# A change to a kernel

A Trainium2 kernel in raw Bass. Each change is traced through the code before it is run; then its result is given, and at the end why.

## The inputs

From the reference program:

~~~python
kernel_name = 'mk_flamingo_gated_d2_seqx_r8_5a8bd6'
~~~

The reference program's inputs, by name, type and shape:

~~~text
x: float32 [2, 512, 128]
ctx_512: float32 [2, 77, 64]
g_xattn: float32 [2]
g_ffn: float32 [2]
L0_xattn_Wq: float32 [128, 1024]
L0_xattn_Wk: float32 [64, 1024]
L0_xattn_Wv: float32 [64, 1024]
L0_xattn_Wo: float32 [1024, 128]
L0_xattn_bo: float32 [128]
L0_ffn_w_gate: float32 [512, 128]
L0_ffn_w_up: float32 [512, 128]
L0_ffn_w_down: float32 [128, 512]
L1_xattn_ln1_g: float32 [128]
L1_xattn_ln1_b: float32 [128]
L1_xattn_ln2_g: float32 [128]
L1_xattn_ln2_b: float32 [128]
L1_xattn_a1_wq: float32 [16, 128, 32]
L1_xattn_a1_wk: float32 [16, 128, 32]
L1_xattn_a1_wv: float32 [16, 128, 32]
L1_xattn_a1_li1_w: float32 [512, 128]
L1_xattn_a1_li1_b: float32 [128]
L1_xattn_a1_lnx_g: float32 [128]
L1_xattn_a1_lnx_b: float32 [128]
L1_xattn_a1_lny_g: float32 [128]
L1_xattn_a1_lny_b: float32 [128]
L1_xattn_a1_ln3_g: float32 [128]
L1_xattn_a1_ln3_b: float32 [128]
L1_xattn_a1_li2_w: float32 [128, 512]
L1_xattn_a1_li2_b: float32 [512]
L1_xattn_a1_li3_w: float32 [512, 128]
L1_xattn_a1_li3_b: float32 [128]
L1_xattn_a2_wq: float32 [16, 128, 32]
L1_xattn_a2_wk: float32 [16, 64, 32]
L1_xattn_a2_wv: float32 [16, 64, 32]
L1_xattn_a2_li1_w: float32 [512, 128]
L1_xattn_a2_li1_b: float32 [128]
L1_xattn_a2_lnx_g: float32 [128]
L1_xattn_a2_lnx_b: float32 [128]
L1_xattn_a2_lny_g: float32 [64]
L1_xattn_a2_lny_b: float32 [64]
L1_xattn_a2_ln3_g: float32 [128]
L1_xattn_a2_ln3_b: float32 [128]
L1_xattn_a2_li2_w: float32 [128, 512]
L1_xattn_a2_li2_b: float32 [512]
L1_xattn_a2_li3_w: float32 [512, 128]
L1_xattn_a2_li3_b: float32 [128]
L1_ffn_Wr: float32 [8, 128]
L1_ffn_W1: float32 [8, 128, 512]
L1_ffn_b1: float32 [8, 512]
L1_ffn_W2: float32 [8, 512, 128]
L1_ffn_b2: float32 [8, 128]
~~~

## The kernel

This version passes the check below. Parts that the changes do not touch are left out, as marked.

~~~python
from contextlib import ExitStack
import numpy as np
import concourse.bass as bass
import concourse.mybir as mybir
from concourse.alu_op_type import AluOpType as ALU
F32 = mybir.dt.float32
F32R = mybir.dt.float32r
BF16 = mybir.dt.bfloat16
ACT = mybir.ActivationFunctionType
AX = mybir.AxisListType
P = 128
NB = 2
NT = 4
TOK = NT * P
M = 77
CD = 64
H = 16
HS = 80
NCH = H * HS // P
HID = 512
NF = HID // P
D0 = 64
D1 = 32
HG = P // D1
NG = H // HG
NSTEP = NG * NB
EPS = 1e-5
MAGIC = 1.5 * 2.0 ** 23
PT_SLOTS = 6
ROWS = ["bo", "ln1_g", "ln1_b", "a1_li1_b", "a1_li3_b", "ln2_g", "ln2_b", "a2_li1_b", "a2_li3_b", "b2"]
COLS = ["a1_lnx_g", "a1_lnx_b", "a1_lny_g", "a1_lny_b", "a1_ln3_g", "a1_ln3_b", "a1_li2_b",
        "a2_lnx_g", "a2_lnx_b", "a2_lny_g", "a2_lny_b", "a2_ln3_g", "a2_ln3_b", "a2_li2_b", "f1_b1"]
COL_WIDTH = {c: NF if c in ("a1_li2_b", "a2_li2_b", "f1_b1") else 1 for c in COLS}
COL_AT = {c: sum(COL_WIDTH[x] for x in COLS[:n]) for n, c in enumerate(COLS)}
NCOL = sum(COL_WIDTH.values())
NROW = len(ROWS) * P + 4
LN_SITES = ["x", "f0", "outer", "ln1", "a1", "a1f", "ln2", "a2", "a2f", "f1"]
LN_TRANSPOSED = ["x", "a1", "a1f", "a2", "a2f", "f1"]
FFNS = ["a1f", "a2f", "f1"]
CROSS = ["l0", "a2"]
def build(nc, x, ctx_in, w64, w128, wf0, wa1, wa2, wa2kv, wf1, rows, cols, out):
    with ExitStack() as st:
        def sb(name, shape, dt=F32):
            return st.enter_context(nc.sbuf_tensor(name, shape, dt))
        def sem(name):
            return st.enter_context(nc.semaphore(name))
# ... lines 47 to 50 left out
        x1 = sb("x1", [P, NB, NT, P])
        xb = sb("xb", [P, NB, NT, P])
        xo = sb("xo", [P, NB, NT, P])
# ... lines 54 to 62 left out
        FK = at["FK"].rearrange("p (b n) -> p b n", b=NB)
        FV = at["FV"].rearrange("p (b n) -> p b n", b=NB)
        VO = at["VO"].rearrange("p (b k c) -> p b k c", b=NB, k=NCH)
# ... lines 66 to 68 left out
        PT = arena[:, 0:PT_SLOTS * NT * TOK].rearrange("p (s j n) -> p s j n", s=PT_SLOTS, j=NT)
# ... lines 70 to 73 left out
        V = early[:, :].rearrange("p (t n) -> p t n", t=NB * NT)
# ... lines 75 to 87 left out
        wf1_sb = sb("wf1_sb", [P, 2 * HID + 8])
        rows_sb = sb("rows_sb", [P, NROW])
        cols_sb = sb("cols_sb", [P, NCOL])
        halves = {k: sb(k, [P, TOK], F32R) for k in ("qh", "ql", "kh", "kl")}
        Qs = sb("Qs", [P, 2, HG, TOK], F32R)
        Ks = sb("Ks", [P, 2, HG, TOK], F32R)
        ident = sb("ident", [P, P])
        identb = sb("identb", [P, P], BF16)
        ones = sb("ones", [P, P])
# ... lines 97 to 111 left out
        hmx, hinv = sb("hmx", [P, NB, NT]), sb("hinv", [P, NB, NT])
        nmx, den, rden = sb("nmx", [P, 4, 8]), sb("den", [P, 4, 8]), sb("rden", [P, 4, 8])
        nm1, den1 = sb("nm1", [P, 8, NT]), sb("den1", [P, 8, NT])
        rd1 = sb("rd1", [P, HG, NT])
        rdx = xn[:, 0, :, :].rearrange("p t (h d) -> p t h d", d=D1)
        RT = xn[:, 1, :, :].rearrange("p t n -> p (t n)")
        lg, le = sb("lg", [P, NB, NT, 8]), sb("le", [P, NB, NT, 8])
        lmx, lsum, pg = sb("lmx", [P, NB, NT]), sb("lsum", [P, NB, NT]), sb("pg", [P, NB, NT])
        ps = st.enter_context(nc.psum_tensor("ps", [P, 8, TOK], F32))
        BANKS = {"S0": (0, 2), "S1": (2, 4), "T0": (4, 5), "T1": (5, 6), "A": (6, 7), "B": (7, 8)}
        def bank(res, k=0):
            return ps[:, BANKS[res][0] + k, :]
        def pair(res):
            return ps[:, BANKS[res][0]:BANKS[res][1], :]
        def bank16(res):
            return bank(res).bitcast(BF16)
# ... lines 128 to 151 left out
        f0_done = sem("f0_done")
        hi_ready = sem("hi_ready")
        lo_ready = sem("lo_ready")
        stack_q, stack_k = sem("stack_q"), sem("stack_k")
        V_act, V_dve = sem("V_act"), sem("V_dve")
        nm1_ready, exp1_done, masked = sem("nm1_ready"), sem("exp1_done"), sem("masked")
        pt_act, pt_dve, pv1_done = sem("pt_act"), sem("pt_dve"), sem("pv1_done")
        rd1_ready, rdx_ready, RT_ready, OT_ready = (sem("rd1_ready"), sem("rdx_ready"), sem("RT_ready"),
                                                    sem("OT_ready"))
        gelu_done = sem("gelu_done")
        logits_ready, lexp_done = sem("logits_ready"), sem("lexp_done")
        out_ready, stored = sem("out_ready"), sem("stored")
# ... lines 164 to 166 left out
        where, filled_when, read_when = {}, {}, {}
        def claim(pe, res, key, read_by=None, filled_by=None):
            if res in last:
                pe.wait_ge(*last[res])
            if read_by is None:
                frees[res] += 1
                read_by = (bank_free[res], frees[res])
            if filled_by is None:
                fulls[res] += 1
                filled_by = (bank_full[res], fulls[res])
            where[key], filled_when[key], read_when[key], last[res] = res, filled_by, read_by, read_by
        def filled(ins, key):
            return ins.then_inc(filled_when[key][0], 1)
        def await_bank(eng, key):
            eng.wait_ge(*filled_when[key])
            return where[key]
        def release(ins, key):
            return ins.then_inc(read_when[key][0], 1)
        def nth(site, b):
            return LN_SITES.index(site) * NB + b + 1
        def nthT(site, b):
            return LN_TRANSPOSED.index(site) * NB + b + 1
        def col(name, k=0, n=P):
            return cols_sb[0:n, COL_AT[name] + k:COL_AT[name] + k + 1]
        def row(name):
            n = ROWS.index(name) * P
            return rows_sb[:, n:n + P]
        def row4(name):
            return row(name).unsqueeze(1).to_broadcast([P, NT, P])
        def out_bank(site, b):
            return "AB"[(b + (site == "li1")) % 2]
        FOLD = {
# ... lines 199 to 207 left out
        def proj_groups(site):
            n = FOLD[site]["n"]
            return [range(k, min(k + 3, n)) for k in range(0, n, 3)]
        def fold_groups(site):
            return [(p, ks) for p in range(FOLD[site]["per"]) for ks in proj_groups(site)]
        VO_GROUPS = [range(k, min(k + 4, NCH)) for k in range(0, NCH, 4)]
        n_proj = {s: len(proj_groups(s)) for s in CROSS}
        n_fold = {s: len(fold_groups(s)) for s in CROSS}
        def proj_before(site, kv):
            return sum(2 * n_proj[s] for s in CROSS[:CROSS.index(site)]) + kv * n_proj[site]
        def fold_before(site, kv):
            return sum(2 * n_fold[s] for s in CROSS[:CROSS.index(site)]) + kv * n_fold[site]
        FFN_W = {
# ... lines 221 to 224 left out
        NU = NB * NT * 2
        PIECES = [[(0, 0), (0, 1), (0, 2), (0, 3)], [(1, 1), (1, 2), (1, 3)], [(2, 2), (3, 2), (2, 3), (3, 3)]]
        NHB = NB * H
        def head(n):
            k = n // HG
            return k, k % NB, k // NB, n % HG
        @block.tensor
        def _(pe):
            def transposes(key, res, src, n, width=P, parts=P):
                for t in range(n):
                    m = pe.transpose(bank(res)[0:width, t * parts:(t + 1) * parts], src(t), ident[0:parts, 0:parts])
                filled(m, key)
            def ln_transposes(site, b):
                pe.wait_ge(xn_ready, nth(site, b))
                res = "AB"[b]
                claim(pe, res, ("ln", site, b), read_by=(ynT_ready, b + 1) if site == "a1" else
                      (xnT_ready, nthT(site, b)))
                transposes(("ln", site, b), res, lambda t: xn[:, b, t, :], NT)
            def ctx_transposes(name, src):
                claim(pe, "T0", name, read_by=(ctxT_ready, 1 + (name == "ctxnT")))
                for b in range(NB):
                    m = pe.transpose(bank("T0")[0:CD, b * M:(b + 1) * M], src[:, b, :], ident[0:M, 0:M])
                filled(m, name)
# ... lines 248 to 334 left out
            def ffn_down(site, b):
                w2 = FFN_W[site][1]
                pe.wait_ge(gelu_done, FFNS.index(site) * NB + b + 1)
                res = out_bank(site, b)
                claim(pe, res, ("out", site, b))
                for t in range(NT):
                    for k in range(NF):
                        m = pe.matmul(bank(res)[:, t * P:(t + 1) * P], hid[:, b, k, t * P:(t + 1) * P],
                                      w2[:, k * P:(k + 1) * P], start=(k == 0), stop=(k == NF - 1))
                filled(m, ("out", site, b))
# ... lines 345 to 394 left out
            ln_transposes("a1", 0)
            ln_transposes("a1", 1)
            pe.wait_ge(loaded["wa1"], 16)
            def project(k, which):
                b, g = k % NB, k // NB
                if which == "q":
                    pe.wait_ge(xnT_ready, nthT("a1", b))
                else:
                    pe.wait_ge(ynT_ready, b + 1)
                w, src = (wa1_sb[:, 0, :], xnT) if which == "q" else (wa1_sb[:, 1, :], ynT)
                claim(pe, "B", (which, k), read_by=(lo_ready, 2 * k + 1 + (which == "k")))
                filled(pe.matmul(bank("B"), w[:, g * P:(g + 1) * P], src[:, b, :], start=True, stop=True),
                       (which, k))
            def scores(n, u):
                k, b, g, j = head(n)
                res = f"S{u}"
                claim(pe, res, ("s1", n, u), read_by=(exp1_done, NT * n + 2 * u + 2))
                for q in range(2):
                    i = 2 * u + q
                    m = pe.matmul(bank(res, q), Qs[:, k % 2, j, i * P:(i + 1) * P], Ks[:, k % 2, j, :],
                                  start=True, stop=True)
                filled(m, ("s1", n, u))
            def p_transposes(n, piece):
                res = f"T{(3 * n + piece) % 2}"
                blocks = PIECES[piece]
                pe.wait_ge(masked, NT * n + max(i for i, _ in blocks) + 1)
                claim(pe, res, ("p1", n, piece),
                      read_by=((pt_dve, 2 * n + 1), (pt_act, n + 1), (pt_dve, 2 * n + 2))[piece])
                transposes(("p1", n, piece), res,
                           lambda q: pring[:, n % 2, blocks[q][0], blocks[q][1] * P:(blocks[q][1] + 1) * P],
                           len(blocks))
            def values(k):
                b, g = k % NB, k // NB
                n1 = HG * (k + 1)
                pe.wait_ge(pt_act, n1)
                pe.wait_ge(pt_dve, 2 * n1)
                claim(pe, "A", ("o1", k), read_by=(OT_ready, k + 1), filled_by=(pv1_done, k + 1))
                for jb in reversed(range(NT)):
                    width = (jb + 1) * P
                    for h in range(HG):
                        slot = (HG * k + h) % PT_SLOTS
                        m = pe.matmul(bank("A")[h * D1:(h + 1) * D1, 0:width],
                                      V[:, b * NT + jb, (g * HG + h) * D1:(g * HG + h + 1) * D1],
                                      PT[:, slot, jb, 0:width], start=(jb == NT - 1), stop=(jb == 0))
                filled(m, ("o1", k))
                pe.wait_ge(rdx_ready, k + 1)
                claim(pe, "B", ("rt", k), read_by=(RT_ready, k + 1))
                transposes(("rt", k), "B", lambda t: rdx[:, t, :, :].rearrange("p h d -> p (h d)"), NT)
            project(0, "q")
            project(0, "k")
            for t in range(NB * NT):
                b = t // NT
                pe.wait_ge(ynT_ready, b + 1)
                claim(pe, f"T{t % 2}", ("v", t), read_by=((V_act, V_dve)[t % 2], t // 2 + 1))
                filled(pe.matmul(bank(f"T{t % 2}"), ynT[:, b, t % NT * P:(t % NT + 1) * P], wa1_sb[:, 2, :],
                                 start=True, stop=True), ("v", t))
            for n in range(NHB + 2):
                if n < NHB:
                    k = n // HG
                    if n % HG == 0:
                        pe.wait_ge(stack_q, 16 * 16 * (k + 1))
                        pe.wait_ge(stack_k, 16 * 16 * (k + 1))
                    scores(n, 0)
                if n >= 2 and (n - 2) % HG == HG - 1:
                    if n - 2 == HG - 1:
                        pe.wait_ge(V_act, NB * NT // 2)
                        pe.wait_ge(V_dve, NB * NT // 2)
                    values((n - 2) // HG)
                if 1 <= n <= NHB:
                    p_transposes(n - 1, 0)
                    p_transposes(n - 1, 1)
                if n < NHB:
                    scores(n, 1)
                if 1 <= n <= NHB:
                    p_transposes(n - 1, 2)
                if n < NHB and k + 1 < NSTEP and n % HG < 2:
                    project(k + 1, "qk"[n % HG])
            def li1(b):
                pe.wait_ge(OT_ready, NSTEP - 1 + b)
                res = out_bank("li1", b)
                claim(pe, res, ("out", "li1", b))
                for t in range(NT):
                    for g in range(NG):
                        m = pe.matmul(bank(res)[:, t * P:(t + 1) * P], hid[:, b, g, t * P:(t + 1) * P],
                                      wa1_sb[:, 3, g * P:(g + 1) * P], start=(g == 0), stop=(g == NG - 1))
                filled(m, ("out", "li1", b))
# ... lines 481 to 511 left out
        def _(sp):
            sp.dma_start(ctx_sb[:, :, :], ctx_in).then_inc(loaded["ctx"], 16)
            sp.dma_start(r[:, :, :, :], x).then_inc(loaded["x"], 16)
            sp.dma_start(early[0:CD, 2048:4096], w64).then_inc(loaded["w64"], 16)
            sp.dma_start(early[:, 0:2048], w128).then_inc(loaded["w128"], 16)
            sp.dma_start(rows_sb[:, :], rows.to_broadcast([P, NROW])).then_inc(loaded["rows"], 16)
            sp.dma_start(cols_sb[:, :], cols).then_inc(loaded["cols"], 16)
            sp.dma_start(wf0_sb, wf0).then_inc(loaded["wf0"], 16)
            sp.dma_start(wa1_sb[:, :, :], wa1).then_inc(loaded["wa1"], 16)
            sp.dma_start(wa2kv_sb[:, :, :], wa2kv).then_inc(loaded["wa2kv"], 16)
            sp.dma_start(wa2_sb[:, :, :], wa2).then_inc(loaded["wa2"], 16)
            sp.dma_start(wf1_sb[:, :], wf1).then_inc(loaded["wf1"], 16)
            for k in range(NSTEP):
                for name, stack, halves_of, done in (("q", Qs, "hhll", stack_q), ("k", Ks, "hlhl", stack_k)):
                    sp.wait_ge(lo_ready, 2 * k + (1 if name == "q" else 2))
                    if k >= 2 and name == "q":
                        await_bank(sp, ("s1", HG * (k - 1) - 1, 1))
                    for j in range(HG):
                        for c in range(4):
                            src = halves[name + halves_of[c]]
                            sp.dma_start(stack[c * D1:(c + 1) * D1, k % 2, j, :].bitcast(F32),
                                         src[j * D1:(j + 1) * D1, :].bitcast(F32)).then_inc(done, 16)
            for b in range(NB):
                sp.wait_ge(out_ready, b + 1)
                sp.dma_start(out[:, b, :, :], xo[:, b, :, :]).then_inc(stored, 16)
            sp.wait_ge(stored, 16 * NB)
        @block.gpsimd
        def _(pool):
            pool.memset(ident[:, :], 0.0).then_inc(pool_step, 1)
            pool.memset(ones[:, :], 1.0).then_inc(pool_consts, 1)
            pool.memset(minus_half[:, :], -0.5).then_inc(pool_consts, 1)
            pool.wait_ge(pool_step, 1)
            pool.affine_select(out=ident[:, :], in_=ident[:, :], compare_op=ALU.not_equal, fill=1.0, base=0,
                               pattern=[[-1, P]], channel_multiplier=1).then_inc(pool_consts, 1)
            pool.wait_ge(pool_consts, 3)
            pool.tensor_copy(identb[:, :], ident[:, :]).then_inc(pool_consts, 2)
            def zero_pads():
                for f in (FK, FV):
                    for b in range(NB):
                        pads = f[:, b, :].rearrange("p (h s) -> p h s", s=HS)[:, :, M:HS]
                        pool.memset(pads, 0.0).then_inc(pads_zero, 1)
                for s in range(2):
                    pads = Pc[:, s, :].rearrange("p (h s) -> p h s", s=HS)[:, :, M:HS]
                    pool.memset(pads, 0.0).then_inc(pads_zero, 1)
            def power(site):
                for b in range(NB):
                    pool.wait_ge(var_ready, nth(site, b))
                    pool.tensor_tensor(rstd[:, b, :], var[:, b, :], minus_half[:, :], ALU.pow).then_inc(rstd_ready, 1)
            zero_pads()
            power("x")
            pool.wait_ge(cvar_ready, 1)
            pool.tensor_tensor(crstd[:, :], cvar[:, :], minus_half[0:M, 0:NB], ALU.pow).then_inc(crstd_ready, 1)
            for site in ("f0", "outer", "ln1", "a1"):
                power(site)
            def repeat_sums(k):
                pool.wait_ge(rd1_ready, k + 1)
                pool.tensor_copy(rdx[:, :, :, :],
                                 rd1[:, :, :].rearrange("p h t -> p t h").unsqueeze(3)
                                 .to_broadcast([P, NT, HG, D1])).then_inc(rdx_ready, 1)
            for n in range(NHB):
                for i in range(NT):
                    pool.wait_ge(exp1_done, NT * n + i + 1)
                    blk = pring[:, n % 2, i, i * P:(i + 1) * P]
                    pool.affine_select(out=blk, in_=blk, compare_op=ALU.is_gt, fill=0.0, base=0,
                                       pattern=[[1, P]], channel_multiplier=-1).then_inc(masked, 1)
                if n and n % HG == 0:
                    repeat_sums(n // HG - 1)
            repeat_sums(NSTEP - 1)
            pool.wait_ge(pv1_done, NSTEP)
            zero_pads()
            for site in ("a1f", "ln2", "a2", "a2f", "f1"):
                power(site)
        @block.scalar
        def _(act):
            steps = [0]
            def settle(ins):
                steps[0] += 1
                ins.then_inc(act_step, 1)
                act.wait_ge(act_step, steps[0])
            def ln_evac(site, b, names=None, dst=None, last=True):
                key = ("ln", site, b)
                res = await_bank(act, key)
                dst = xnT if dst is None else dst
                if names:
                    ins = act.activation(dst[:, b, :], bank(res), ACT.Identity, bias=col(names[1]),
                                         scale=col(names[0]))
                else:
                    ins = act.activation(dst[:, b, :], bank(res), ACT.Copy)
                if last:
                    release(ins, key)
                else:
                    ins.then_inc(xnT_ready, 1)
            def fold(site):
                f = FOLD[site]
                for kv in range(2):
                    for n, ks in enumerate(proj_groups(site)):
                        key = ("proj", site, kv, n)
                        res = await_bank(act, key)
                        if kv == 1 and n == 0:
                            await_bank(act, ("fold", site, 0, n_fold[site] - 1))
                        ins = act.activation(pr[:, ks[0]:ks[-1] + 1, :].rearrange("p k n -> p (k n)"),
                                             bank(res)[:, 0:len(ks) * NB * M], ACT.Copy)
                        release(ins, key)
            def cross(site):
# ... lines 616 to 618 left out
                for i in range(NU + 1):
# ... lines 620 to 629 left out
                    if i >= 1:
# ... lines 631 to 634 left out
                        key = ("pt", site, j, "T0")
                        await_bank(act, key)
                        c0 = j % 2 * 5 + 2
                        ins = act.activation(PTc[:, j // 2 % 2, c0:c0 + 3, :].rearrange("p k n -> p (k n)"),
                                             bank("T0")[:, 0:3 * P], ACT.Copy)
                        release(ins, key)
            def gelu(site, b):
                for k in range(NF):
                    key = ("up", site, b, k // 2)
                    res = await_bank(act, key)
                    ins = act.activation(hid[:, b, k, :], bank(res, k % 2), ACT.Gelu, bias=col(FFN_W[site][2], k))
                    if k % 2:
                        release(ins, key)
            act.wait_ge(loaded["rows"], 16)
            act.activation(tg[:, :], rows_sb[:, len(ROWS) * P:NROW], ACT.Tanh).then_inc(gates_ready, 1)
            await_bank(act, "ctxT")
            release(act.activation(ctxT[:, :], bank("T0")[0:CD, 0:NB * M], ACT.Copy), "ctxT")
            ln_evac("x", 0)
# ... lines 653 to 655 left out
            for b in range(NB):
                await_bank(act, ("xq", b))
                release(act.activation(xqT[:, b, :], bank16("T0")[:, 0:TOK], ACT.Copy),
                        ("xq", b))
            for n in range(NB * NT + 2):
                if n < NB * NT:
                    b, t = n // NT, n % NT
                    act.wait_ge(dg_ready, b + 1)
                    res = await_bank(act, ("gu", n))
                    if n >= 2:
                        act.wait_ge(hround_ready, n - 1)
                    act.activation(sg[:, n % 2, :], bank(res, 0), ACT.Silu,
                                   scale=dg[:, b, t:t + 1]).then_inc(silu_ready, 1)
                if 1 <= n <= NB * NT:
                    j = n - 1
                    act.wait_ge(hround_ready, j + 1)
                    if j >= 2:
                        await_bank(act, ("hq", j - 2))
                    act.activation(hqb[:, j % 2, :], hq_f[:, j % 2, :], ACT.Copy, bias=-MAGIC).then_inc(hq_ready, 1)
            for b in range(NB):
                ln_evac("a1", b, ("a1_lnx_g", "a1_lnx_b"), last=False)
                ln_evac("a1", b, ("a1_lny_g", "a1_lny_b"), dst=ynT)
            def high_half(k, which):
                if k:
                    act.wait_ge(stack_q if which == "q" else stack_k, 16 * 16 * k)
                await_bank(act, (which, k))
                act.activation(halves[which + "h"][:, :], bank("B"), ACT.Copy,
                               scale=float(D1) ** -0.5 if which == "q" else 1.0).then_inc(hi_ready, 1)
            def sums_across(k):
                await_bank(act, ("rt", k))
                release(act.activation(RT[:, :], bank("B"), ACT.Copy), ("rt", k))
            high_half(0, "q")
            high_half(0, "k")
            for t in range(NB * NT):
                if t % 2 == 0:
                    key = ("v", t)
                    res = await_bank(act, key)
                    release(act.activation(V[:, t, :], bank(res), ACT.Copy), key)
            for n in range(NHB + 1):
                for u in range(2):
                    if n < NHB:
                        act.wait_ge(nm1_ready, 2 * n + u + 1)
                        res = where[("s1", n, u)]
                        for q in range(2):
                            i = 2 * u + q
                            ins = act.activation(pring[:, n % 2, i, :], bank(res, q), ACT.Exp,
                                                 bias=nm1[:, n % 8, i:i + 1], accum_out=den1[:, n % 8, i:i + 1])
                            ins.then_inc(exp1_done, 1)
                    if u == 0 and n >= 1:
                        key = ("p1", n - 1, 1)
                        res = await_bank(act, key)
                        if n - 1 >= PT_SLOTS:
                            act.wait_ge(pv1_done, (n - 1 - PT_SLOTS) // HG + 1)
                        ins = act.activation(PT[:, (n - 1) % PT_SLOTS, 1:NT, P:2 * P],
                                             bank(res)[:, 0:3 * P].rearrange("p (j n) -> p j n", j=3), ACT.Copy)
                        release(ins, key)
                k = n // HG
                if n > HG and n % HG == 1:
                    sums_across(k - 1)
                if n < NHB and k + 1 < NSTEP and n % HG < 2:
                    high_half(k + 1, "qk"[n % HG])
            sums_across(NSTEP - 1)
            await_bank(act, "ctxnT")
            release(act.activation(ctxnT[:, :], bank("T0")[0:CD, 0:NB * M], ACT.Identity,
                                   bias=col("a2_lny_b", n=CD), scale=col("a2_lny_g", n=CD)),
# ... lines 721 to 742 left out
        def _(dve):
            steps = [0]
            def did(ins):
                steps[0] += 1
                ins.then_inc(dve_step, 1)
                return ins
            freed = []
            def read_out(ins, key):
                freed.append(read_when[key])
                release(ins, key)
            def settle():
                dve.wait_ge(dve_step, steps[0])
                while freed:
                    dve.wait_ge(*freed.pop(0))
            def ln_stats(site, b, src):
                for t in range(NT):
                    did(dve.bn_stats(stats[:, b, t, :], src[:, b, t, :]))
                settle()
                for t in range(NT):
                    did(dve.bn_aggr(mv[:, b, t, :], stats[:, b, t, :]))
                settle()
                dve.tensor_scalar(var[:, b, :], mv[:, b, :, 1], EPS, None, ALU.add).then_inc(var_ready, 1)
# ... lines 765 to 780 left out
            def ln(site, src, affine=None, dst=None):
                for b in range(NB):
                    ln_stats(site, b, src)
                for b in range(NB):
                    ln_norm(site, b, src, affine, dst)
# ... lines 786 to 795 left out
                            ins = dve.tensor_scalar(dst, src[:, :, b, :], f["scale"] if kv == 0 else 1.0, None,
                                                    ALU.mult)
# ... lines 798 to 833 left out
            def out4(site, b):
                key = ("out", site, b)
                return bank(await_bank(dve, key)).rearrange("p (t n) -> p t n", t=NT), key
# ... lines 837 to 899 left out
            for n in range(NB * NT + 1):
                if n < NB * NT:
                    b, t = n // NT, n % NT
                    h = hh_[:, n % 2, :]
                    await_bank(dve, ("gu", n))
                    dve.wait_ge(silu_ready, n + 1)
                    res = where[("gu", n)]
# ... lines 907 to 923 left out
                if n >= 1:
                    j = n - 1
                    if j >= 2:
                        dve.wait_ge(f0_done, j - 1)
                    res = await_bank(dve, ("hq", j))
                    release(dve.tensor_copy(hqT[:, j % 2, :], bank16(res)[:, 0:HID]), ("hq", j))
            for b in range(NB):
# ... lines 931 to 942 left out
            ln("outer", r)
            ln("ln1", xn, ("ln1_g", "ln1_b"), x1)
            ln("a1", x1)
            def low_half(k, which):
                scale = float(D1) ** -0.5 if which == "q" else 1.0
                dve.wait_ge(hi_ready, 2 * k + (1 if which == "q" else 2))
                if k:
                    dve.wait_ge(stack_q if which == "q" else stack_k, 16 * 16 * k)
                await_bank(dve, (which, k))
                ins = dve.scalar_tensor_tensor(halves[which + "l"][:, :], bank("B"), scale,
                                               halves[which + "h"][:, :].bitcast(F32), ALU.mult, ALU.subtract)
                release(ins, (which, k))
            low_half(0, "q")
            low_half(0, "k")
            for t in range(NB * NT):
                if t % 2:
                    key = ("v", t)
                    res = await_bank(dve, key)
                    release(dve.tensor_copy(V[:, t, :], bank(res)), key)
            for b in range(NB):
                did(dve.tensor_tensor(xb[:, b, :, :], x1[:, b, :, :], row4("a1_li1_b"), ALU.add))
            def pt_copy(n, piece):
                key = ("p1", n, piece)
                res = await_bank(dve, key)
                if n >= PT_SLOTS:
                    dve.wait_ge(pv1_done, (n - PT_SLOTS) // HG + 1)
                slot = n % PT_SLOTS
                if piece == 0:
                    dst, src = PT[:, slot, :, 0:P], bank(res).rearrange("p (j n) -> p j n", j=NT)
                else:
                    dst, src = PT[:, slot, 2:4, 2 * P:4 * P], bank(res).rearrange("p (j n) -> p j n", j=2)
                release(dve.tensor_copy(dst, src), key)
            def normalise(k):
                b, g = k % NB, k // NB
                dve.wait_ge(RT_ready, k + 1)
                await_bank(dve, ("o1", k))
                release(dve.tensor_tensor(hid[:, b, g, :], bank("A"), RT[:, :], ALU.mult),
                        ("o1", k))
            for n in range(NHB + 1):
                for u in range(2):
                    if n < NHB:
                        res = await_bank(dve, ("s1", n, u))
                        dve.tensor_reduce(nm1[:, n % 8, 2 * u:2 * u + 2], pair(res), AX.X, ALU.max,
                                          negate=True).then_inc(nm1_ready, 1)
                    if n >= 1:
                        pt_copy(n - 1, 2 * u)
                k = n // HG
                if n >= 1 and n % HG == 0:
                    dve.wait_ge(exp1_done, NT * n)
                    j0 = HG * (k - 1) % 8
                    dve.reciprocal(rd1[:, :, :], den1[:, j0:j0 + HG, :]).then_inc(rd1_ready, 1)
                if n > HG and n % HG == 1:
                    normalise(k - 1)
                if n < NHB and k + 1 < NSTEP and n % HG < 2:
                    low_half(k + 1, "qk"[n % HG])
            normalise(NSTEP - 1)
            for b in (0, 1):
                src, key = out4("li1", b)
                read_out((dve.tensor_tensor(xo[:, b, :, :], src, xb[:, b, :, :], ALU.add)), key)
# ... lines 1002 to 1040 left out
            for b in range(NB):
                await_bank(dve, ("logits", b))
                src = bank("T0")[:, 0:NT * 8].rearrange("p (t e) -> p t e", e=8)
                did(dve.tensor_reduce(lmx[:, b, :], src, AX.X, ALU.max))
# ... lines 1045 to 1065 left out
def kernel(**inp):
# ... lines 1067 to 1069 left out
    E = 7
    def chunks(w):
        return w.reshape(-1, P, w.shape[1]).transpose(1, 0, 2)
    def heads(w):
        return w.transpose(1, 0, 2).reshape(w.shape[1], -1)
    def tall(v):
        v = v if v.size % P == 0 else np.concatenate([v, np.zeros(P - v.size, v.dtype)])
        return v.reshape(-1, P).T
# ... lines 1078 to 1103 left out
    for name, v in data.items():
        arrays["in_" + name] = np.ascontiguousarray(v)
        args[name] = nc.dram_tensor("in_" + name, v.shape, mybir.dt.from_np(v.dtype), kind="ExternalInput").ap()
    args["out"] = nc.dram_tensor("out_0", (P, NB, NT, P), F32, kind="ExternalOutput").ap()
# ... lines 1108 to 1111 left out
~~~

## The check

Each version is built for the chip and then run in the instruction-level simulator with its race detector on. The run must end, and the outputs must be finite and agree with the reference within bounds. A version can fail by a data race, a semaphore race, a deadlock, NaN or inf, wrong values, a read of memory that it has not written, or a refusal by the build. The simulator fills memory that was never written with NaN and refuses most reads of bytes that still belong to an earlier tile.

## Change 1, to the kernel above

~~~diff
--- before.py
+++ after.py
@@ -88,9 +88,11 @@
         wf1_sb = sb("wf1_sb", [P, 2 * HID + 8])
         rows_sb = sb("rows_sb", [P, NROW])
         cols_sb = sb("cols_sb", [P, NCOL])
-        halves = {k: sb(k, [P, TOK], F32R) for k in ("qh", "ql", "kh", "kl")}
-        Qs = sb("Qs", [P, 2, HG, TOK], F32R)
-        Ks = sb("Ks", [P, 2, HG, TOK], F32R)
+        halves = {k: sb(k, [P, NB, TOK], F32R) for k in ("qh", "ql")}
+        for k, place in (("kh", xo), ("kl", xb)):
+            halves[k] = place[:, :, :, :].rearrange("p b t n -> p b (t n)").bitcast(F32R)
+        Qs = sb("Qs", [P, HG, NB, TOK], F32R)
+        Ks = sb("Ks", [P, HG, NB, TOK], F32R)
         ident = sb("ident", [P, P])
         identb = sb("identb", [P, P], BF16)
         ones = sb("ones", [P, P])
@@ -112,7 +114,6 @@
         hmx, hinv = sb("hmx", [P, NB, NT]), sb("hinv", [P, NB, NT])
         nmx, den, rden = sb("nmx", [P, 4, 8]), sb("den", [P, 4, 8]), sb("rden", [P, 4, 8])
         nm1, den1 = sb("nm1", [P, 8, NT]), sb("den1", [P, 8, NT])
-        rd1 = sb("rd1", [P, HG, NT])
         rdx = xn[:, 0, :, :].rearrange("p t (h d) -> p t h d", d=D1)
         RT = xn[:, 1, :, :].rearrange("p t n -> p (t n)")
         lg, le = sb("lg", [P, NB, NT, 8]), sb("le", [P, NB, NT, 8])
@@ -156,8 +157,7 @@
         V_act, V_dve = sem("V_act"), sem("V_dve")
         nm1_ready, exp1_done, masked = sem("nm1_ready"), sem("exp1_done"), sem("masked")
         pt_act, pt_dve, pv1_done = sem("pt_act"), sem("pt_dve"), sem("pv1_done")
-        rd1_ready, rdx_ready, RT_ready, OT_ready = (sem("rd1_ready"), sem("rdx_ready"), sem("RT_ready"),
-                                                    sem("OT_ready"))
+        rdx_ready, RT_ready, OT_ready = sem("rdx_ready"), sem("RT_ready"), sem("OT_ready")
         gelu_done = sem("gelu_done")
         logits_ready, lexp_done = sem("logits_ready"), sem("lexp_done")
         out_ready, stored = sem("out_ready"), sem("stored")
@@ -225,6 +225,11 @@
         NU = NB * NT * 2
         PIECES = [[(0, 0), (0, 1), (0, 2), (0, 3)], [(1, 1), (1, 2), (1, 3)], [(2, 2), (3, 2), (2, 3), (3, 3)]]
         NHB = NB * H
+        def projection(m):
+            return "qqkk"[m % 4], m % 2, m // 4
+        def halves_free(eng, m):
+            if m >= 4:
+                eng.wait_ge(stack_q if projection(m)[0] == "q" else stack_k, 16 * 4 * HG * (m // 4))
         def head(n):
             k = n // HG
             return k, k % NB, k // NB, n % HG
@@ -395,80 +400,95 @@
             ln_transposes("a1", 0)
             ln_transposes("a1", 1)
             pe.wait_ge(loaded["wa1"], 16)
-            def project(k, which):
-                b, g = k % NB, k // NB
+            def project(m):
+                which, b, g = projection(m)
                 if which == "q":
                     pe.wait_ge(xnT_ready, nthT("a1", b))
                 else:
                     pe.wait_ge(ynT_ready, b + 1)
                 w, src = (wa1_sb[:, 0, :], xnT) if which == "q" else (wa1_sb[:, 1, :], ynT)
-                claim(pe, "B", (which, k), read_by=(lo_ready, 2 * k + 1 + (which == "k")))
-                filled(pe.matmul(bank("B"), w[:, g * P:(g + 1) * P], src[:, b, :], start=True, stop=True),
-                       (which, k))
+                res = ("B", "A", "S0", "S1")[m] if m < 4 else "B"
+                claim(pe, res, ("qk", m), read_by=(lo_ready, m + 1))
+                filled(pe.matmul(bank(res), w[:, g * P:(g + 1) * P], src[:, b, :], start=True, stop=True), ("qk", m))
             def scores(n, u):
                 k, b, g, j = head(n)
                 res = f"S{u}"
                 claim(pe, res, ("s1", n, u), read_by=(exp1_done, NT * n + 2 * u + 2))
                 for q in range(2):
                     i = 2 * u + q
-                    m = pe.matmul(bank(res, q), Qs[:, k % 2, j, i * P:(i + 1) * P], Ks[:, k % 2, j, :],
+                    m = pe.matmul(bank(res, q), Qs[:, j, b, i * P:(i + 1) * P], Ks[:, j, b, :],
                                   start=True, stop=True)
                 filled(m, ("s1", n, u))
+            turn = [0]
+            def next_T():
+                turn[0] += 1
+                return f"T{turn[0] % 2}"
             def p_transposes(n, piece):
-                res = f"T{(3 * n + piece) % 2}"
+                res = next_T()
                 blocks = PIECES[piece]
                 pe.wait_ge(masked, NT * n + max(i for i, _ in blocks) + 1)
                 claim(pe, res, ("p1", n, piece),
-                      read_by=((pt_dve, 2 * n + 1), (pt_act, n + 1), (pt_dve, 2 * n + 2))[piece])
+                      read_by=((pt_act, n + 1), (pt_dve, 2 * n + 1), (pt_dve, 2 * n + 2))[piece])
                 transposes(("p1", n, piece), res,
                            lambda q: pring[:, n % 2, blocks[q][0], blocks[q][1] * P:(blocks[q][1] + 1) * P],
                            len(blocks))
-            def values(k):
+            def values(k, key_blocks):
                 b, g = k % NB, k // NB
-                n1 = HG * (k + 1)
-                pe.wait_ge(pt_act, n1)
-                pe.wait_ge(pt_dve, 2 * n1)
-                claim(pe, "A", ("o1", k), read_by=(OT_ready, k + 1), filled_by=(pv1_done, k + 1))
-                for jb in reversed(range(NT)):
+                if NT - 1 in key_blocks:
+                    n1 = HG * (k + 1)
+                    pe.wait_ge(pt_act, n1)
+                    pe.wait_ge(pt_dve, 2 * n1)
+                    claim(pe, "A", ("o1", k), read_by=(OT_ready, k + 1), filled_by=(pv1_done, k + 1))
+                for jb in key_blocks:
                     width = (jb + 1) * P
                     for h in range(HG):
                         slot = (HG * k + h) % PT_SLOTS
                         m = pe.matmul(bank("A")[h * D1:(h + 1) * D1, 0:width],
                                       V[:, b * NT + jb, (g * HG + h) * D1:(g * HG + h + 1) * D1],
                                       PT[:, slot, jb, 0:width], start=(jb == NT - 1), stop=(jb == 0))
-                filled(m, ("o1", k))
+                if 0 in key_blocks:
+                    filled(m, ("o1", k))
+            def sums_transposes(k):
                 pe.wait_ge(rdx_ready, k + 1)
-                claim(pe, "B", ("rt", k), read_by=(RT_ready, k + 1))
-                transposes(("rt", k), "B", lambda t: rdx[:, t, :, :].rearrange("p h d -> p (h d)"), NT)
-            project(0, "q")
-            project(0, "k")
+                res = next_T()
+                claim(pe, res, ("rt", k), read_by=(RT_ready, k + 1))
+                transposes(("rt", k), res, lambda t: rdx[:, t, :, :].rearrange("p h d -> p (h d)"), NT)
+            for m in range(4):
+                project(m)
             for t in range(NB * NT):
                 b = t // NT
                 pe.wait_ge(ynT_ready, b + 1)
                 claim(pe, f"T{t % 2}", ("v", t), read_by=((V_act, V_dve)[t % 2], t // 2 + 1))
                 filled(pe.matmul(bank(f"T{t % 2}"), ynT[:, b, t % NT * P:(t % NT + 1) * P], wa1_sb[:, 2, :],
                                  start=True, stop=True), ("v", t))
-            for n in range(NHB + 2):
+            pe.wait_ge(V_act, NB * NT // 2)
+            pe.wait_ge(V_dve, NB * NT // 2)
+            for n in range(NHB + 3):
+                k = (n - 1) // HG - 1
                 if n < NHB:
-                    k = n // HG
-                    if n % HG == 0:
-                        pe.wait_ge(stack_q, 16 * 16 * (k + 1))
-                        pe.wait_ge(stack_k, 16 * 16 * (k + 1))
+                    if n % (NB * HG) < HG:
+                        pair_no = n // (NB * HG) * HG + n % HG
+                        pe.wait_ge(stack_q, 16 * 4 * (pair_no + 1))
+                        pe.wait_ge(stack_k, 16 * 4 * (pair_no + 1))
                     scores(n, 0)
-                if n >= 2 and (n - 2) % HG == HG - 1:
-                    if n - 2 == HG - 1:
-                        pe.wait_ge(V_act, NB * NT // 2)
-                        pe.wait_ge(V_dve, NB * NT // 2)
-                    values((n - 2) // HG)
+                if n >= HG and n % HG == 1:
+                    values(k, (3,))
+                if n >= HG and n % HG == 2:
+                    values(k, (1, 0))
                 if 1 <= n <= NHB:
                     p_transposes(n - 1, 0)
                     p_transposes(n - 1, 1)
                 if n < NHB:
                     scores(n, 1)
+                if n >= HG and n % HG == 1:
+                    values(k, (2,))
+                if n >= HG and n % HG == 2:
+                    sums_transposes(k)
                 if 1 <= n <= NHB:
                     p_transposes(n - 1, 2)
-                if n < NHB and k + 1 < NSTEP and n % HG < 2:
-                    project(k + 1, "qk"[n % HG])
+                g, e = n // (NB * HG) + 1, n % (NB * HG) - 1
+                if g < NG and 0 <= e < 4:
+                    project(4 * g + e)
             def li1(b):
                 pe.wait_ge(OT_ready, NSTEP - 1 + b)
                 res = out_bank("li1", b)
@@ -521,16 +541,16 @@
             sp.dma_start(wa2kv_sb[:, :, :], wa2kv).then_inc(loaded["wa2kv"], 16)
             sp.dma_start(wa2_sb[:, :, :], wa2).then_inc(loaded["wa2"], 16)
             sp.dma_start(wf1_sb[:, :], wf1).then_inc(loaded["wf1"], 16)
-            for k in range(NSTEP):
-                for name, stack, halves_of, done in (("q", Qs, "hhll", stack_q), ("k", Ks, "hlhl", stack_k)):
-                    sp.wait_ge(lo_ready, 2 * k + (1 if name == "q" else 2))
-                    if k >= 2 and name == "q":
-                        await_bank(sp, ("s1", HG * (k - 1) - 1, 1))
-                    for j in range(HG):
+            for g in range(NG):
+                for j in range(HG):
+                    if g:
+                        await_bank(sp, ("s1", NB * HG * (g - 1) + HG + j, 1))
+                    for name, stack, halves_of, done in (("q", Qs, "hhll", stack_q), ("k", Ks, "hlhl", stack_k)):
+                        sp.wait_ge(lo_ready, 4 * g + (2 if name == "q" else 4))
                         for c in range(4):
                             src = halves[name + halves_of[c]]
-                            sp.dma_start(stack[c * D1:(c + 1) * D1, k % 2, j, :].bitcast(F32),
-                                         src[j * D1:(j + 1) * D1, :].bitcast(F32)).then_inc(done, 16)
+                            sp.dma_start(stack[c * D1:(c + 1) * D1, j, :, :].bitcast(F32),
+                                         src[j * D1:(j + 1) * D1, :, :].bitcast(F32)).then_inc(done, 16)
             for b in range(NB):
                 sp.wait_ge(out_ready, b + 1)
                 sp.dma_start(out[:, b, :, :], xo[:, b, :, :]).then_inc(stored, 16)
@@ -563,20 +583,12 @@
             pool.tensor_tensor(crstd[:, :], cvar[:, :], minus_half[0:M, 0:NB], ALU.pow).then_inc(crstd_ready, 1)
             for site in ("f0", "outer", "ln1", "a1"):
                 power(site)
-            def repeat_sums(k):
-                pool.wait_ge(rd1_ready, k + 1)
-                pool.tensor_copy(rdx[:, :, :, :],
-                                 rd1[:, :, :].rearrange("p h t -> p t h").unsqueeze(3)
-                                 .to_broadcast([P, NT, HG, D1])).then_inc(rdx_ready, 1)
             for n in range(NHB):
                 for i in range(NT):
                     pool.wait_ge(exp1_done, NT * n + i + 1)
                     blk = pring[:, n % 2, i, i * P:(i + 1) * P]
                     pool.affine_select(out=blk, in_=blk, compare_op=ALU.is_gt, fill=0.0, base=0,
                                        pattern=[[1, P]], channel_multiplier=-1).then_inc(masked, 1)
-                if n and n % HG == 0:
-                    repeat_sums(n // HG - 1)
-            repeat_sums(NSTEP - 1)
             pool.wait_ge(pv1_done, NSTEP)
             zero_pads()
             for site in ("a1f", "ln2", "a2", "a2f", "f1"):
@@ -675,23 +687,23 @@
             for b in range(NB):
                 ln_evac("a1", b, ("a1_lnx_g", "a1_lnx_b"), last=False)
                 ln_evac("a1", b, ("a1_lny_g", "a1_lny_b"), dst=ynT)
-            def high_half(k, which):
-                if k:
-                    act.wait_ge(stack_q if which == "q" else stack_k, 16 * 16 * k)
-                await_bank(act, (which, k))
-                act.activation(halves[which + "h"][:, :], bank("B"), ACT.Copy,
+            def high_half(m):
+                which, b, g = projection(m)
+                halves_free(act, m)
+                res = await_bank(act, ("qk", m))
+                act.activation(halves[which + "h"][:, b, :], bank(res), ACT.Copy,
                                scale=float(D1) ** -0.5 if which == "q" else 1.0).then_inc(hi_ready, 1)
             def sums_across(k):
-                await_bank(act, ("rt", k))
-                release(act.activation(RT[:, :], bank("B"), ACT.Copy), ("rt", k))
-            high_half(0, "q")
-            high_half(0, "k")
+                res = await_bank(act, ("rt", k))
+                release(act.activation(RT[:, :], bank(res), ACT.Copy), ("rt", k))
+            for m in range(4):
+                high_half(m)
             for t in range(NB * NT):
                 if t % 2 == 0:
                     key = ("v", t)
                     res = await_bank(act, key)
                     release(act.activation(V[:, t, :], bank(res), ACT.Copy), key)
-            for n in range(NHB + 1):
+            for n in range(NHB + 4):
                 for u in range(2):
                     if n < NHB:
                         act.wait_ge(nm1_ready, 2 * n + u + 1)
@@ -701,20 +713,19 @@
                             ins = act.activation(pring[:, n % 2, i, :], bank(res, q), ACT.Exp,
                                                  bias=nm1[:, n % 8, i:i + 1], accum_out=den1[:, n % 8, i:i + 1])
                             ins.then_inc(exp1_done, 1)
-                    if u == 0 and n >= 1:
-                        key = ("p1", n - 1, 1)
+                    if u == 0 and 1 <= n <= NHB:
+                        key = ("p1", n - 1, 0)
                         res = await_bank(act, key)
                         if n - 1 >= PT_SLOTS:
                             act.wait_ge(pv1_done, (n - 1 - PT_SLOTS) // HG + 1)
-                        ins = act.activation(PT[:, (n - 1) % PT_SLOTS, 1:NT, P:2 * P],
-                                             bank(res)[:, 0:3 * P].rearrange("p (j n) -> p j n", j=3), ACT.Copy)
+                        ins = act.activation(PT[:, (n - 1) % PT_SLOTS, :, 0:P],
+                                             bank(res).rearrange("p (j n) -> p j n", j=NT), ACT.Copy)
                         release(ins, key)
-                k = n // HG
-                if n > HG and n % HG == 1:
-                    sums_across(k - 1)
-                if n < NHB and k + 1 < NSTEP and n % HG < 2:
-                    high_half(k + 1, "qk"[n % HG])
-            sums_across(NSTEP - 1)
+                    if u == 0 and n > HG and n % HG == 3:
+                        sums_across(n // HG - 1)
+                g, e = n // (NB * HG) + 1, n % (NB * HG) - 2
+                if g < NG and 0 <= e < 4:
+                    high_half(4 * g + e)
             await_bank(act, "ctxnT")
             release(act.activation(ctxnT[:, :], bank("T0")[0:CD, 0:NB * M], ACT.Identity,
                                    bias=col("a2_lny_b", n=CD), scale=col("a2_lny_g", n=CD)),
@@ -943,59 +954,62 @@
             ln("outer", r)
             ln("ln1", xn, ("ln1_g", "ln1_b"), x1)
             ln("a1", x1)
-            def low_half(k, which):
+            def low_half(m):
+                which, b, g = projection(m)
                 scale = float(D1) ** -0.5 if which == "q" else 1.0
-                dve.wait_ge(hi_ready, 2 * k + (1 if which == "q" else 2))
-                if k:
-                    dve.wait_ge(stack_q if which == "q" else stack_k, 16 * 16 * k)
-                await_bank(dve, (which, k))
-                ins = dve.scalar_tensor_tensor(halves[which + "l"][:, :], bank("B"), scale,
-                                               halves[which + "h"][:, :].bitcast(F32), ALU.mult, ALU.subtract)
-                release(ins, (which, k))
-            low_half(0, "q")
-            low_half(0, "k")
+                dve.wait_ge(hi_ready, m + 1)
+                halves_free(dve, m)
+                res = await_bank(dve, ("qk", m))
+                ins = dve.scalar_tensor_tensor(halves[which + "l"][:, b, :], bank(res), scale,
+                                               halves[which + "h"][:, b, :].bitcast(F32), ALU.mult, ALU.subtract)
+                release(ins, ("qk", m))
+            for m in range(4):
+                low_half(m)
             for t in range(NB * NT):
                 if t % 2:
                     key = ("v", t)
                     res = await_bank(dve, key)
                     release(dve.tensor_copy(V[:, t, :], bank(res)), key)
-            for b in range(NB):
-                did(dve.tensor_tensor(xb[:, b, :, :], x1[:, b, :, :], row4("a1_li1_b"), ALU.add))
             def pt_copy(n, piece):
                 key = ("p1", n, piece)
                 res = await_bank(dve, key)
                 if n >= PT_SLOTS:
                     dve.wait_ge(pv1_done, (n - PT_SLOTS) // HG + 1)
                 slot = n % PT_SLOTS
-                if piece == 0:
-                    dst, src = PT[:, slot, :, 0:P], bank(res).rearrange("p (j n) -> p j n", j=NT)
+                if piece == 1:
+                    dst, src = PT[:, slot, 1:NT, P:2 * P], bank(res)[:, 0:3 * P].rearrange("p (j n) -> p j n", j=3)
                 else:
                     dst, src = PT[:, slot, 2:4, 2 * P:4 * P], bank(res).rearrange("p (j n) -> p j n", j=2)
                 release(dve.tensor_copy(dst, src), key)
+            def inverse_sums(k):
+                dve.wait_ge(exp1_done, NT * HG * (k + 1))
+                j0 = HG * k % 8
+                dve.reciprocal(rdx[:, :, :, :], den1[:, j0:j0 + HG, :].rearrange("p h t -> p t h").unsqueeze(3)
+                               .to_broadcast([P, NT, HG, D1])).then_inc(rdx_ready, 1)
             def normalise(k):
                 b, g = k % NB, k // NB
                 dve.wait_ge(RT_ready, k + 1)
                 await_bank(dve, ("o1", k))
                 release(dve.tensor_tensor(hid[:, b, g, :], bank("A"), RT[:, :], ALU.mult),
                         ("o1", k))
-            for n in range(NHB + 1):
+            for n in range(NHB + 4):
                 for u in range(2):
                     if n < NHB:
                         res = await_bank(dve, ("s1", n, u))
                         dve.tensor_reduce(nm1[:, n % 8, 2 * u:2 * u + 2], pair(res), AX.X, ALU.max,
                                           negate=True).then_inc(nm1_ready, 1)
-                    if n >= 1:
-                        pt_copy(n - 1, 2 * u)
-                k = n // HG
-                if n >= 1 and n % HG == 0:
-                    dve.wait_ge(exp1_done, NT * n)
-                    j0 = HG * (k - 1) % 8
-                    dve.reciprocal(rd1[:, :, :], den1[:, j0:j0 + HG, :]).then_inc(rd1_ready, 1)
-                if n > HG and n % HG == 1:
-                    normalise(k - 1)
-                if n < NHB and k + 1 < NSTEP and n % HG < 2:
-                    low_half(k + 1, "qk"[n % HG])
-            normalise(NSTEP - 1)
+                    if 1 <= n <= NHB:
+                        pt_copy(n - 1, 1 + u)
+                if n >= 1 and n % HG == 0 and n <= NHB:
+                    inverse_sums(n // HG - 1)
+                if n > HG and n % HG == 3:
+                    normalise(n // HG - 1)
+                g, e = n // (NB * HG) + 1, n % (NB * HG) - 2
+                if g < NG and 0 <= e < 4:
+                    low_half(4 * g + e)
+            dve.wait_ge(stack_k, 16 * 4 * HG * NG)
+            for b in range(NB):
+                did(dve.tensor_tensor(xb[:, b, :, :], x1[:, b, :, :], row4("a1_li1_b"), ALU.add))
             for b in (0, 1):
                 src, key = out4("li1", b)
                 read_out((dve.tensor_tensor(xo[:, b, :, :], src, xb[:, b, :, :], ALU.add)), key)
~~~

### Trace

1. Hunks in order.
- `halves`: "qh"/"ql" become [P, NB, TOK]; "kh" and "kl" become views of `xo` and `xb`. `Qs`/`Ks` are now indexed [j, b].
- `rd1`, `rd1_ready` and Pool's `repeat_sums` go. DVE's `inverse_sums` writes `rdx` directly.
- `projection(m)` and `halves_free` replace the (k, which) keys. The first four projections use B, A, S0, S1, later ones B.
- `p_transposes` takes its bank from `next_T()`. Piece 0 moves to ACT and piece 1 to DVE.
- `values` is split over two trips. The "rt" transposes move from B to `next_T()`.
- The SP stack loop runs per (g, j), and PE waits per j on `stack_q`/`stack_k`.
- ACT and DVE loops run to NHB + 4, with `sums_across` and `normalise` at n % 4 == 3. The `xb` bias add moves to the end.

2. Space. Four halves of 2 KiB were 8 KiB; two of 4 KiB are 8 KiB. `Qs` stays at 2·4·512·4 = 16 KiB, as does `Ks`. `rd1` leaves, so the total shrinks.

3. Do `kh`/`kl` collide with `xo`/`xb`? The printed writers of those buffers are the `xb` add and the li1 add. The first now follows `dve.wait_ge(stack_k, 16 * 4 * HG * NG)` = 1024, which is all 64 K-stack DMAs. The li1 add into `xo` comes later on the same engine. Earlier uses, if any, lie in left-out lines.

4. Projections. m = 0..3 gives q0, q1, k0, k1, freed by `lo_ready` 1..4. `scores(0, 0)` claims S0 and waits for `lo_ready` 3; `scores(0, 1)` claims S1 and waits for 4. For g = 1, PE projects at n = 1..4, and ACT and DVE consume at n = 2..5. `halves_free` waits for 256, every DMA of g = 0. SP for g = 1, j = 0 waits for `lo_ready` 6 and 8 and the fill of ("s1", 4, 1). PE needs its result at n = 8, so this chain moves. `stack[..., j]` is last read by head 4 + j of the preceding group, which is exactly the key SP awaits.

5. Does a PE wait of 64 on `stack_q` mean the j = 0 rows have landed? At g = 0 SP issues j = 0's four Q DMAs, then those of j = 1, 2, 3, with no wait on completion between them. All sixteen increment `stack_q`. The Trainium skill's DMA page says two in-flight DMAs sharing one semaphore can satisfy an intermediate count before the earlier one has landed, and that completion is not FIFO per issuing engine. The waits for 64, 128 and 192 are therefore not closed by the chip's rules; the replaced code waited for 256, the whole set. This is an open hazard: whether the detector objects depends on how it orders DMAs of one queue.

6. `inverse_sums(0)` runs at DVE n = 4 after `exp1_done` 16 and reads den1 slots 0..3. Its output [P, NT, HG, D1] matches the broadcast input. The next write of `rdx`, at n = 8, follows `normalise(0)` at n = 7, which waits for `RT_ready` 1, hence after the transposes that read it. The reciprocal is an SBUF-to-SBUF fp32 operation on VectorE. Nothing is wrong here.

7. `values`: at n = 5, (5-1)//4 - 1 = 0, part (3,) then (2,); at n = 6, (1, 0), filling `pv1_done` 1. Head 6 overwrites slot 0 and needs `pv1_done` (6-6)//4+1 = 1, which PE produces at n = 6 before the transposes of head 6 at n = 7. Last trips: n = 33 and 34 give k = 7. Bank A gets no other claim in between, so the split accumulation survives.

8. T banks, by hand. `next_T` returns T1 for odd turns and T0 for even.
- n = 1 uses turns 1, 2, 3; n = 2: 4, 5, 6; n = 3: 7, 8, 9; n = 4: 10, 11, 12; n = 5: 13, 14, 15.
- n = 6: p(5,0) turn 16, T0; p(5,1) turn 17, T1; `sums_transposes(0)` turn 18, T0; p(5,2) turn 19, T1.
- n = 7: p(6,0) turn 20, T0.

Does p(6,0) depend on the reader of "rt" 0? `claim` does `pe.wait_ge(*last[res])`. For T0 the last claim is ("rt", 0) with `read_by=(RT_ready, k + 1)`, so PE waits for `RT_ready` 1 before it transposes head 6's piece 0.

9. Who raises `RT_ready` to 1? Only ACT, in `sums_across(0)`, at n = 7, since `n // HG - 1` = 0 and 7 % 4 = 3. ACT's order at n = 7, u = 0 is: two exps of head 7, then `key = ("p1", n - 1, 0)` with `await_bank`, then the PT copy, and only then `sums_across`. That key is ("p1", 6, 0), the bank PE has not been allowed to fill.

Could the await be met by the "rt" fill? Both claims take `fulls["T0"]` counts; p(6,0) has the count one above rt's, so rt's increment falls one short. Could another engine release it? DVE's `normalise(0)` only waits on `RT_ready`. `scores(7, 0)` comes before the blocked claim, so ACT does finish its two exps and reach the await. PE then sits at p(6,0), and ACT sits at the await in front of the instruction PE needs. Wait order within each engine's stream is fixed, so no schedule avoids this.

10. Does anything stop the run earlier for certain? p(5,2) on T1 waits for p(5,1)'s copy by DVE at n = 6, u = 0, which is reachable. `masked` 28 for p(6,0) needs `exp1_done` 28, raised at ACT n = 6. PE therefore does reach the blocked claim.

11. Weighing. The circular wait PE p(6,0) → `RT_ready` 1 → ACT `sums_across(0)` → ACT await of p(6,0) follows from printed lines on every schedule. The shared stack semaphore in step 5 is met earlier in time, but it fails only if the detector treats DMAs of one queue as unordered. The certain fault ranks first: the forecast is a hang in the eighth trip of the attention loop, with a semaphore race as the lesser alternative.

Verdict before the run: it deadlocks (chance of passing: 3 in 100).

### Result

The version failed with a semaphore race.

~~~text
SemaphoreRace: PE (I-635) waits for semaphore $160 stack_q >= 64, which can be met by SP (I-2285) (incremented it to 16), SP (I-2286) (incremented it to 32), SP (I-2287) (incremented it to 48), SP (I-2288) (incremented it to 64) and also by SP (I-2296) (incremented it to 96), SP (I-2297) (incremented it to 112), SP (I-2298) (incremented it to 128), SP (I-2305) (incremented it to 144): on hardware the wait may pass after either.
~~~

## Trying a fix

Step 5 found it: PE's `stack_q` >= 64 counts the j = 0 DMAs, I-2285 to I-2288. I-2296 to I-2298 (96 to 128, j = 1) and I-2305 (144, j = 2) are unordered with it. Each j needs its own `stack_q` and `stack_k`; step 9's circular wait is mended too.

~~~diff
--- before.py
+++ after.py
@@ -154,5 +154,6 @@
         hi_ready = sem("hi_ready")
         lo_ready = sem("lo_ready")
-        stack_q, stack_k = sem("stack_q"), sem("stack_k")
+        stack_q = [sem(f"stack_q{j}") for j in range(HG)]
+        stack_k = [sem(f"stack_k{j}") for j in range(HG)]
         V_act, V_dve = sem("V_act"), sem("V_dve")
         nm1_ready, exp1_done, masked = sem("nm1_ready"), sem("exp1_done"), sem("masked")
@@ -230,5 +231,6 @@
         def halves_free(eng, m):
             if m >= 4:
-                eng.wait_ge(stack_q if projection(m)[0] == "q" else stack_k, 16 * 4 * HG * (m // 4))
+                for done in (stack_q if projection(m)[0] == "q" else stack_k):
+                    eng.wait_ge(done, 16 * 4 * (m // 4))
         def head(n):
             k = n // HG
@@ -468,7 +470,6 @@
                 if n < NHB:
                     if n % (NB * HG) < HG:
-                        pair_no = n // (NB * HG) * HG + n % HG
-                        pe.wait_ge(stack_q, 16 * 4 * (pair_no + 1))
-                        pe.wait_ge(stack_k, 16 * 4 * (pair_no + 1))
+                        pe.wait_ge(stack_q[n % HG], 16 * 4 * (n // (NB * HG) + 1))
+                        pe.wait_ge(stack_k[n % HG], 16 * 4 * (n // (NB * HG) + 1))
                     scores(n, 0)
                 if n >= HG and n % HG == 1:
@@ -551,5 +552,5 @@
                             src = halves[name + halves_of[c]]
                             sp.dma_start(stack[c * D1:(c + 1) * D1, j, :, :].bitcast(F32),
-                                         src[j * D1:(j + 1) * D1, :, :].bitcast(F32)).then_inc(done, 16)
+                                         src[j * D1:(j + 1) * D1, :, :].bitcast(F32)).then_inc(done[j], 16)
             for b in range(NB):
                 sp.wait_ge(out_ready, b + 1)
@@ -714,4 +715,6 @@
                                                  bias=nm1[:, n % 8, i:i + 1], accum_out=den1[:, n % 8, i:i + 1])
                             ins.then_inc(exp1_done, 1)
+                    if u == 0 and n > HG and n % HG == 3:
+                        sums_across(n // HG - 1)
                     if u == 0 and 1 <= n <= NHB:
                         key = ("p1", n - 1, 0)
@@ -722,6 +725,4 @@
                                              bank(res).rearrange("p (j n) -> p j n", j=NT), ACT.Copy)
                         release(ins, key)
-                    if u == 0 and n > HG and n % HG == 3:
-                        sums_across(n // HG - 1)
                 g, e = n // (NB * HG) + 1, n % (NB * HG) - 2
                 if g < NG and 0 <= e < 4:
@@ -1008,7 +1009,9 @@
                 if g < NG and 0 <= e < 4:
                     low_half(4 * g + e)
-            dve.wait_ge(stack_k, 16 * 4 * HG * NG)
+            for done in stack_k:
+                dve.wait_ge(done, 16 * 4 * NG)
             for b in range(NB):
                 did(dve.tensor_tensor(xb[:, b, :, :], x1[:, b, :, :], row4("a1_li1_b"), ALU.add))
+            settle()
             for b in (0, 1):
                 src, key = out4("li1", b)
~~~

Each stack wait now counts every DMA issued so far on its semaphore; the next four follow the PE fill or `lo_ready`. `sums_across` runs before the await of ("p1", 6, 0), so `RT_ready` 1 can rise. `settle()` orders the moved `xb` add before the li1 add that reads it. Six more semaphores are taken. The main risk is a left-out use of `xo`, `xb` or the stack semaphores. Chance of passing: 82 in 100.

The patched version passed the check.

The pass bears out the per-j semaphores: the patch cures the reported race and keeps the per-head start, though it was not run on a chip. The `sums_across` move and `settle()` were not tested alone, so neither is proven necessary by a run. `settle()` makes DVE wait for the `xb` adds. The move puts the ACT copy into `RT` ahead of the ACT copy of piece 0 when `n % HG == 3` and `HG < n <= NHB`; PE fills "rt" before that piece anyway.

## Why change 1 failed

The rule comes from the message and from the Trainium skill's DMA page: a shared semaphore's intermediate count can pass before the earlier DMA has landed. A chip could therefore read `Qs` or `Ks` rows too early (not run).

The replaced kernel was protected because it waited for `16 * 16 * (k + 1)`, the whole set, and the next set was held back by `lo_ready`.

The trace in hindsight. Step 5 reached the cause, but step 11 discounted it. It said the fault "fails only if the detector treats DMAs of one queue as unordered", although step 5 had just cited completion as not FIFO per issuing engine. PE meets `pe.wait_ge(stack_q, 16 * 4 * (pair_no + 1))` at n = 0, before the blocked claim at n = 7, so the race should have ranked first.

The hang of steps 8 and 9 recounts correctly: turn 18 and turn 20 are both T0. It follows from the printed lines but was never reached in a run. The patched version does not have it, because `sums_across` now stands ahead of the await of ("p1", 6, 0) in the same trip.

Step 3 closed the moved `xb` add without its same-engine reader. In the failing version no printed wait covers the completion of that add before the li1 add reads `xb`; the patched version adds `settle()`. No run reported that place.

Step 10 gives a wrong count: piece 0 holds only blocks with i = 0, so p(6,0) waits for `masked` 4·6 + 0 + 1 = 25, and 28 is the count for p(6,2). The exp behind count 25 also runs at ACT n = 6, so PE still reaches the blocked claim.

To carry over. When a wait on a whole batch of DMAs is split into waits on parts of it, check for each threshold that every later increment of the same semaphore is ordered after the wait, or after the increments that the wait counts. Where one is ordered after neither, the count does not identify which DMAs have landed.
